# A change to a kernel

A Trainium2 kernel in raw Bass. Each change is traced through the code before it is run; then its result is given, and at the end why.

## The kernel

This version passes the check below. Parts that the changes do not touch are left out, as marked.

~~~python
from contextlib import ExitStack
import concourse.bass as bass
from concourse import mybir
from concourse.alu_op_type import AluOpType as ALU
ACT = mybir.ActivationFunctionType
AX = mybir.AxisListType
F32 = mybir.dt.float32
F32R = mybir.dt.float32r
BF16 = mybir.dt.bfloat16
I32 = mybir.dt.int32
P = 128
WARM_UP = 6
EPS = 1e-6
EXPONENT_BITS = 0x7F800000
F8_LEAST_NORMAL = 2.0 ** -6
F8_ROUNDER = 1.5 * 2.0 ** 20
F8_LARGEST = 464.0
BF16_OVERFLOW = 7.319348e35
def adaln_ffn(nc, x, cond, rms_w, wg_W, wg_b, gg_W, gg_b, W1, b1, W2, b2, W3, b3,
              ffn_kernel, input_scale, kernel_scale, ffn_bias, out):
    B, S, H = x.shape
    E, _, M = W1.shape
    G = gg_W.shape[0]
    T = B * S // P
    HT = T // 2
    N = HT * P
    MT = M // P
    U = 2 * E
    PB = P // B
    assert (H, B, MT, N, G, E) == (P, 2, 2, 512, 32, 8)
    LOOP_FROM, LOOP_TURNS = 4, 2
    LOOP_END = LOOP_FROM + 4 * LOOP_TURNS
    x_tokens = x.rearrange("b (q t) h -> (b q) t h", t=T)
    out_tokens = out.rearrange("b (q t) h -> (b q) t h", t=T)
    TAIL = {U - 4: (E - 2, 0), U - 3: (E - 1, 0), U - 2: (E - 2, 1), U - 1: (E - 1, 1)}
    def place(u):
        expert, half = TAIL.get(u, (u // 2, u % 2))
        return expert, expert % 2, half, u % 2
    def loop_place(i, n):
        return i * 2 + n // 2, n // 2 % 2, n % 2, n % 2
    def wait(engine, sem, value):
        if not isinstance(value, int) or value > 0:
            engine.wait_ge(sem, value)
    with ExitStack() as ctx:
        def sb(name, shape, dt):
            return ctx.enter_context(nc.sbuf_tensor(name, shape, dt))
        def sem(name):
            return ctx.enter_context(nc.semaphore(name))
        x_tok = sb("x_tok", [P, T, H], F32)
# ... lines 50 to 52 left out
        w_raw = [sb("w1_raw", [P, 2, 1, M], F32), sb("w2_raw", [P, 2, MT, M], F32), sb("w3_raw", [P, 2, MT, H], F32)]
        w_hi = [sb("w1_hi", [P, 2, 1, M], F32R), sb("w2_hi", [P, 2, MT, M], F32R), sb("w3_hi", [P, 2, MT, H], F32R)]
        w_lo = [sb("w1_lo", [P, 2, 1, M], F32R), sb("w2_lo", [P, 2, MT, M], F32R), sb("w3_lo", [P, 2, MT, H], F32R)]
# ... lines 56 to 58 left out
        b3_sb = sb("b3_sb", [E, H], F32)
# ... lines 60 to 95 left out
        cw_T = sb("cw_T", [E, T * P], F32)
        cw_row = sb("cw_row", [1, E, T * P], F32)
        cw_bc = sb("cw_bc", [P, E, T * P], F32)
        s_in = sb("s_in", [P, 1], F32)
        s_k = sb("s_k", [P, 1], F32)
        s_hi = sb("s_hi", [P, 2], F32R)
        s_lo = sb("s_lo", [P, 2], F32)
        inv = sb("inv", [P, 2], F32)
        inv_hi = sb("inv_hi", [P, 2], F32R)
        inv_rest = sb("inv_rest", [P, 2], F32)
        inv_err = sb("inv_err", [P, 2], F32)
        inv_lo = sb("inv_lo", [P, 2], F32)
        one = sb("one", [P, 2], F32)
        s_both = sb("s_both", [P, 1], F32)
        k_raw = sb("k_raw", [P, H], BF16)
        k_q = sb("k_q", [P, H], BF16)
        bias_bc = sb("bias_bc", [P, H], BF16)
# ... lines 113 to 115 left out
        q_a = sb("q_a", [P, 2, N], F32)
        q_v = sb("q_v", [P, 2, N], F32)
        q_m = sb("q_m", [P, 2, N], I32)
        q_r = sb("q_r", [P, 2, N], F32)
        q_s = sb("q_s", [P, 2, N], F32)
        cond_q = sb("cond_q", [P, 2, N], BF16)
        nan_q = sb("nan_q", [P, 2, N], BF16)
        k_nan = sb("k_nan", [P, H], BF16)
        y_bf = sb("y_bf", [P, 2, N], BF16)
        y_biased = sb("y_biased", [P, 2, N], BF16)
        y_out = sb("y_out", [P, 2, N], F32)
        def bank(name):
            return ctx.enter_context(nc.psum_tensor(name, [P, N], F32))
        acc = [bank("acc0"), bank("acc1")]
# ... lines 130 to 135 left out
        genre_loaded = sem("genre_loaded")
        bias_loaded = sem("bias_loaded")
        b3_loaded = sem("b3_loaded")
        ffn_loaded = sem("ffn_loaded")
        ffn_bias_loaded = sem("ffn_bias_loaded")
        warm_ready = sem("warm_ready")
        zeroed = sem("zeroed")
# ... lines 143 to 159 left out
        cwT_ps = sem("cwT_ps")
        cwT_ready = sem("cwT_ready")
        cw_row_loaded = sem("cw_row_loaded")
        cw_bc_ready = sem("cw_bc_ready")
        w_hi_ready = [sem(f"w{l + 1}_hi_ready") for l in range(3)]
        w_lo_ready = [sem(f"w{l + 1}_lo_ready") for l in range(3)]
# ... lines 166 to 178 left out
        k_q_ready = sem("k_q_ready")
        first_mixed = sem("first_mixed")
        scales_ready = sem("scales_ready")
# ... lines 182 to 184 left out
        QUOTIENT, ROUNDED = 3, 7
# ... lines 186 to 189 left out
        stored = sem("stored")
        PIECES = ((0, 0, N), (1, 0, N // 2), (1, N // 2, N))
        OUT_ORDER = ((0, 0, N, 1), (1, 0, N // 2, 1), (1, N // 2, N, 2))
# ... lines 193 to 195 left out
        def _(sp):
            def load_weights(l, expert, slot):
                W = (W1, W2, W3)[l]
                src = W[expert:expert + 1, :, :] if isinstance(expert, int) else W[bass.ds(expert, 1), :, :]
                sp.dma_start(w_raw[l][:, slot, :, :], src.rearrange("e (k p) n -> p (e k) n", p=P))\
                    .then_inc(w_loaded[l][slot], 16)
            sp.dma_start(x_tok[:, 0:HT, :], x_tokens[:, 0:HT, :]).then_inc(x_loaded[0], 16)
            load_weights(0, 0, 0)
            sp.dma_start(x_tok[:, HT:T, :], x_tokens[:, HT:T, :]).then_inc(x_loaded[1], 16)
            sp.dma_start(bias_rows[0:E * MT, :], b1.rearrange("e (m p) -> (e m) p", p=P)).then_inc(bias_loaded, 16)
            sp.dma_start(bias_rows[E * MT:2 * E * MT, :], b2.rearrange("e (m p) -> (e m) p", p=P)).then_inc(bias_loaded, 16)
            load_weights(1, 0, 0)
            load_weights(0, 1, 1)
            load_weights(2, 0, 0)
            load_weights(1, 1, 1)
            load_weights(2, 1, 1)
            with sp.Fori(0, (E - 2) // 2) as i:
                for slot in range(2):
                    for l in (0, 1, 2):
                        sp.wait_ge(w_lo_ready[l], i * 2 + (slot + 1))
                        load_weights(l, i * 2 + (2 + slot), slot)
            for h, c0, c1, n in OUT_ORDER:
                t0, t1 = h * HT + c0 // P, h * HT + c1 // P
                sp.wait_ge(y_out_ready[h], n)
                sp.dma_start(out_tokens[:, t0:t1, :], y_out[:, h, c0:c1].rearrange("p (t f) -> p t f", f=H))\
                    .then_inc(stored, 16)
            sp.wait_ge(stored, 16 * len(PIECES))
        @block.gpsimd
        def _(pool):
# ... lines 225 to 230 left out
            for e in range(E):
                pool.memset(order[:, :, e:e + 1], float(E - e)).then_inc(consts_ready, 1)
            pool.dma_start(condT[:, :], cond.rearrange("b g -> g b"), allow_slow_non_contiguous=True).then_inc(genre_loaded, 16)
            pool.dma_start(genre_rhs[0:G, :], gg_W).then_inc(genre_loaded, 16)
            pool.dma_start(genre_rhs[G:G + 1, :], wg_b.rearrange("(o e) -> o e", o=1)).then_inc(genre_loaded, 16)
            pool.dma_start(genre_rhs[G + 1:G + 2, :], gg_b.rearrange("(o e) -> o e", o=1)).then_inc(genre_loaded, 16)
            def low_part(l, expert, slot):
                pool.wait_ge(w_hi_ready[l], expert + 1)
                pool.tensor_tensor(w_lo[l][:, slot, :, :], w_raw[l][:, slot, :, :],
                                   w_hi[l][:, slot, :, :].bitcast(F32), ALU.subtract).then_inc(w_lo_ready[l], 1)
            low_part(0, 0, 0)
            pool.wait_ge(x_loaded[1], 16)
            part = x_tok[:, HT:T, :]
            pool.tensor_tensor(x_sq[:, HT:T, :], part, part, ALU.mult).then_inc(x_sq_ready, 1)
            low_part(1, 0, 0)
            pool.wait_ge(consts_ready, 2)
            pool.wait_ge(var_ready, 1)
            pool.tensor_tensor(inv_rms[:, :], var_eps[:, :], minus_half[:, :], ALU.pow).then_inc(inv_rms_ready, 1)
            low_part(0, 1, 1)
            pool.dma_start(b3_sb[:, :], b3).then_inc(b3_loaded, 16)
            pool.dma_start(k_raw[:, :], ffn_kernel).then_inc(ffn_loaded, 16)
            pool.dma_start(s_in[:, :], input_scale.partition_broadcast(P)).then_inc(ffn_loaded, 16)
            pool.dma_start(s_k[:, :], kernel_scale.partition_broadcast(P)).then_inc(ffn_loaded, 16)
            pool.dma_start(bias_bc[:, :], ffn_bias.partition_broadcast(P)).then_inc(ffn_bias_loaded, 16)
            low_part(1, 1, 1)
            low_part(0, 2, 0)
            low_part(2, 0, 0)
            pool.wait_ge(cwT_ready, 2)
            pool.dma_start(cw_row[0:1, :, :], cw_T[:, :]).then_inc(cw_row_loaded, 16)
            low_part(1, 2, 0)
            pool.wait_ge(cw_row_loaded, 16)
            pool.partition_broadcast(cw_bc[:, 1, :], cw_row[0:1, 1, :], P).then_inc(cw_bc_ready, 1)
            pool.partition_broadcast(cw_bc[:, 0, :], cw_row[0:1, 0, :], P).then_inc(cw_bc_ready, 1)
            pool.partition_broadcast(cw_bc[:, 2, :], cw_row[0:1, 2, :], P).then_inc(cw_bc_ready, 1)
            low_part(0, 3, 1)
            low_part(2, 1, 1)
            pool.partition_broadcast(cw_bc[:, 3, :], cw_row[0:1, 3, :], P).then_inc(cw_bc_ready, 1)
            low_part(1, 3, 1)
            for e in range(4, E):
                pool.partition_broadcast(cw_bc[:, e, :], cw_row[0:1, e, :], P).then_inc(cw_bc_ready, 1)
            with pool.Fori(0, LOOP_TURNS) as i:
                for s in range(LOOP_FROM, LOOP_FROM + 4):
                    k, slot = i * 2 + s // 2, s // 2 % 2
# ... lines 274 to 280 left out
            pool.wait_ge(qr_ready, 1)
            pool.tensor_tensor(q_s[:, 0, :], q_v[:, 0, :], q_r[:, 0, :], ALU.add).then_inc(qs_ready, 1)
            pool.wait_ge(qs_ready, 1)
            pool.tensor_tensor(cond_q[:, 0, :], q_s[:, 0, :], q_r[:, 0, :], ALU.subtract).then_inc(cond_q_ready, 1)
        @block.scalar
        def _(act):
            act.dma_start(wg_raw[:, :], wg_W).then_inc(gate_w_loaded, 16)
            act.dma_start(rms_col[:, :], rms_w.rearrange("(p o) -> p o", o=1)).then_inc(gate_w_loaded, 16)
            def high_part(l, expert, nth, slot):
                act.wait_ge(w_loaded[l][slot], nth * 16)
                if not isinstance(expert, int) or expert >= 2:
                    used, per_expert = ((z1_ready, 2 * MT), (z2_ready, 2 * MT), (l3_done, 2))[l]
                    act.wait_ge(used, (expert - 1) * per_expert)
                act.activation(w_hi[l][:, slot, :, :], w_raw[l][:, slot, :, :], ACT.Copy).then_inc(w_hi_ready[l], 1)
            def relu1(u, bias_count, at):
                _, w_slot, _, slot = at
                act.wait_ge(bias_slot_ready, bias_count)
                wait(act, h1_lo_ready, u - 1)
                for m in range(MT):
                    act.wait_ge(z1_ready, u * 2 + (m + 1))
                    act.activation(h1[:, slot, m, :], z1[m][:, :], ACT.Relu, bias=bias_slot[:, w_slot, 0, m:m + 1])\
                        .then_inc(h1_ready, 1)
                act.wait_ge(h1_ready, u * 2 + 2)
                wait(act, z2_ready, u * 2 - 2)
                act.activation(h1_hi[:, slot, :, :], h1[:, slot, :, :], ACT.Copy).then_inc(h1_hi_ready, 1)
            def relu2(u, at):
                _, w_slot, _, slot = at
                if isinstance(u, int) and u < 4:
                    wait(act, h2_lo_ready, u - 1)
                else:
                    act.wait_ge(h2_scaled, u - 3)
                for m in range(MT):
                    act.wait_ge(z2_ready, u * 2 + (m + 1))
                    act.activation(h2[:, slot, m, :], z2[m][:, :], ACT.Relu, bias=bias_slot[:, w_slot, 1, m:m + 1])\
                        .then_inc(h2_ready, 1)
            high_part(0, 0, 1, 0)
            for h in range(2):
                act.wait_ge(xT_ready, h + 1)
                act.activation(x_hi[:, h, :], misc[h][:, :], ACT.Copy).then_inc(x_hi_ready, 1)
            high_part(1, 0, 1, 0)
            relu1(0, 1, place(0))
            high_part(0, 1, 1, 1)
            act.wait_ge(shifted_ready, 1)
            act.activation(prob[:, :, :], shifted[:, :, :], ACT.Exp).then_inc(prob_ready, 1)
            relu1(1, 1, place(1))
            high_part(1, 1, 1, 1)
            relu2(0, place(0))
            high_part(0, 2, 2, 0)
            high_part(2, 0, 1, 0)
            act.wait_ge(cwT_ps, 2)
            act.activation(cw_T[:, N:2 * N], acc[1][0:E, :], ACT.Copy).then_inc(cwT_ready, 1)
            for s in range(1, LOOP_FROM):
                relu1(s + 1, (s + 1) // 2 + 1, place(s + 1))
                relu2(s, place(s))
# ... lines 335 to 349 left out
            for s in range(LOOP_END, U):
                if s + 1 < U:
                    relu1(s + 1, E, place(s + 1))
                relu2(s, place(s))
                if s in (U - 4, U - 2):
                    expert = E - 2 + (s - (U - 4)) // 2
                    high_part(2, expert, expert // 2 + 1, expert % 2)
            def nan_marks(h, c0, c1, n):
                act.wait_ge(qv_ready if h == 0 else piece_chain[n - 1], 1 if h == 0 else QUOTIENT)
                act.activation(nan_q[:, h, c0:c1], q_v[:, h, c0:c1], ACT.Copy, scale=BF16_OVERFLOW).then_inc(nan_ready[h], 1)
            act.wait_ge(cond_ready, 1)
            act.activation(q_a[:, 0, :], cond_out[:, 0, :], ACT.Copy, scale=inv_lo[:, 0:1]).then_inc(qa_ready, 1)
            for h, c0, c1, n in OUT_ORDER:
                nan_marks(h, c0, c1, n)
            for h, c0, c1, n in OUT_ORDER:
                act.wait_ge(y_ps[h], n)
                act.activation(y_bf[:, h, c0:c1], y_bank[h, c0][:, 0:c1 - c0], ACT.Copy, scale=s_both[:, 0:1])\
                    .then_inc(y_bf_ready[h], 1)
        @block.vector
        def _(dve):
            count = [0]
            def link(instruction):
                count[0] += 1
                instruction.then_inc(dve_chain, 1)
                dve.wait_ge(dve_chain, count[0])
            def per_token(v):
                return v[:, :].unsqueeze(2).to_broadcast([P, T, E])
            def x_low(h):
                dve.wait_ge(x_hi_ready, h + 1)
                dve.tensor_tensor(x_lo[:, h, :], misc[h][:, :], x_hi[:, h, :].bitcast(F32), ALU.subtract)\
                    .then_inc(x_lo_ready, 1)
            dve.memset(warm[:, :], 0.0).then_inc(warm_ready, 1)
            dve.memset(zeros[:, :], 0.0).then_inc(warm_ready, 1)
            dve.memset(one[:, :], 1.0).then_inc(warm_ready, 1)
            dve.wait_ge(x_loaded[0], 16)
            link(dve.tensor_tensor(x_sq[:, 0:HT, :], x_tok[:, 0:HT, :], x_tok[:, 0:HT, :], ALU.mult))
            x_low(0)
            dve.reduce_sum(sum_sq[:, 0:HT], x_sq[:, 0:HT, :], AX.X).then_inc(x_sq_ready, 1)
            dve.wait_ge(gate_w_loaded, 32)
            link(dve.tensor_scalar(wg_scaled[:, :], wg_raw[:, :], rms_col[:, 0:1], None, ALU.mult))
            link(dve.tensor_copy(wg_hi[:, :], wg_scaled[:, :]))
            dve.tensor_tensor(wg_lo[:, :], wg_scaled[:, :], wg_hi[:, :].bitcast(F32), ALU.subtract).then_inc(wg_split, 1)
            x_low(1)
            dve.wait_ge(bias_cols_ps, 1)
            link(dve.tensor_copy(bias_cols[:, :, :, :].rearrange("p l e m -> p (l e m)"), z2[0][:, 0:2 * E * MT]))
            def load_bias_slot(expert, slot):
                src = bias_cols[:, :, expert:expert + 1, :] if isinstance(expert, int) else bias_cols[:, :, bass.ds(expert, 1), :]
                dve.tensor_scalar(bias_slot[:, slot, :, :], src.rearrange("p l o m -> p l (o m)"), 1.0, None, ALU.mult)\
                    .then_inc(bias_slot_ready, 1)
            load_bias_slot(0, 0)
            dve.wait_ge(x_sq_ready, 2)
            link(dve.reduce_sum(sum_sq[:, HT:T], x_sq[:, HT:T, :], AX.X))
            dve.tensor_scalar(var_eps[:, :], sum_sq[:, :], 1.0 / H, EPS, ALU.mult, ALU.add).then_inc(var_ready, 1)
            dve.wait_ge(consts_ready, 2)
            dve.wait_ge(genre_loaded, 64)
# ... lines 405 to 407 left out
            load_bias_slot(1, 1)
            def h1_low(u, at):
                slot = at[3]
                dve.wait_ge(h1_hi_ready, u + 1)
                dve.tensor_tensor(h1_lo[:, slot, :, :], h1[:, slot, :, :], h1_hi[:, slot, :, :].bitcast(F32),
                                  ALU.subtract).then_inc(h1_lo_ready, 1)
            dve.wait_ge(gate_bias_ps, 1)
            dve.tensor_copy(gate_bias[:, :], z2[1][:, 0:E]).then_inc(gate_bias_ready, 1)
            dve.wait_ge(inv_rms_ready, 1)
            dve.wait_ge(logits_ps, 1)
# ... lines 418 to 422 left out
            link(dve.reduce_max(top[:, :], logits[:, :, :], AX.X))
            dve.tensor_tensor(shifted[:, :, :], logits[:, :, :], per_token(top), ALU.subtract).then_inc(shifted_ready, 1)
            dve.wait_ge(consts_ready, 2 + E)
            def choose(of, largest, chosen):
                link(dve.tensor_tensor(ties[:, :, :], of[:, :, :], per_token(largest), ALU.is_equal))
                link(dve.tensor_tensor(ties[:, :, :], ties[:, :, :], order[:, :, :], ALU.mult))
                link(dve.reduce_max(first_of[:, :], ties[:, :, :], AX.X))
                link(dve.tensor_tensor(chosen[:, :, :], ties[:, :, :], per_token(first_of), ALU.is_equal))
            choose(logits, top, chosen1)
            h1_low(0, place(0))
            link(dve.scalar_tensor_tensor(rest[:, :, :], chosen1[:, :, :], -3.0e38, logits[:, :, :], ALU.mult, ALU.add))
            link(dve.reduce_max(second[:, :], rest[:, :, :], AX.X))
            choose(rest, second, chosen2)
            link(dve.tensor_tensor(chosen1[:, :, :], chosen1[:, :, :], chosen2[:, :, :], ALU.add))
            dve.wait_ge(prob_ready, 1)
            link(dve.reduce_sum(prob_sum[:, :], prob[:, :, :], AX.X))
            dve.tensor_tensor(cw[:, :, :], prob[:, :, :], chosen1[:, :, :], ALU.mult)
            link(dve.reciprocal(prob_inv[:, :], prob_sum[:, :]))
            dve.tensor_tensor(cw[:, :, :], cw[:, :, :], per_token(prob_inv), ALU.mult).then_inc(cw_ready, 1)
            h1_low(1, place(1))
            dve.wait_ge(cwT_ps, 1)
            dve.tensor_copy(cw_T[:, 0:N], acc[0][0:E, :]).then_inc(cwT_ready, 1)
            def split_h2(u, at):
                expert, _, half, slot = at
                src = h2[:, slot, :, :]
                dve.wait_ge(h2_ready, u * 2 + 2)
                if not isinstance(expert, int) or expert > 0:
                    dve.wait_ge(cw_bc_ready, 1 if isinstance(expert, int) and expert == 1 else expert + 1)
                    which = slice(expert, expert + 1) if isinstance(expert, int) else bass.ds(expert, 1)
                    mix = cw_bc[:, which, half * N:(half + 1) * N].to_broadcast([P, MT, N])
                    dve.wait_ge(h2_lo_ready, u)
                    dve.tensor_tensor(h2_cw[:, :, :], h2[:, slot, :, :], mix, ALU.mult).then_inc(h2_scaled, 1)
                    dve.wait_ge(h2_scaled, u - 1)
                    dve.wait_ge(l3_done, u - 1)
                    src = h2_cw[:, :, :]
                dve.tensor_copy(h2_hi[:, slot, :, :], src).then_inc(h2_hi_ready, 1)
                dve.wait_ge(h2_hi_ready, u + 1)
                dve.tensor_tensor(h2_lo[:, slot, :, :], src, h2_hi[:, slot, :, :].bitcast(F32),
                                  ALU.subtract).then_inc(h2_lo_ready, 1)
            def mix_first(h):
                dve.wait_ge(l3_done, h + 1)
                dve.wait_ge(cw_bc_ready, 2)
                dve.tensor_tensor(first_mix[:, h, :], misc[h][:, :], cw_bc[:, 0, h * N:(h + 1) * N], ALU.mult)\
                    .then_inc(first_mixed, 1)
            h1_low(2, place(2))
            split_h2(0, place(0))
            dve.wait_ge(ffn_loaded, 48)
            dve.wait_ge(warm_ready, 3)
            for c, s in enumerate((s_in, s_k)):
                col = slice(c, c + 1)
                dve.tensor_copy(s_hi[:, col], s[:, :])
                link(dve.reciprocal(inv[:, col], s[:, :]))
                dve.tensor_tensor(s_lo[:, col], s[:, :], s_hi[:, col].bitcast(F32), ALU.subtract)
                link(dve.tensor_copy(inv_hi[:, col], inv[:, col]))
                link(dve.tensor_tensor(inv_rest[:, col], inv[:, col], inv_hi[:, col].bitcast(F32), ALU.subtract))
                for n, (a, b) in enumerate(((s_hi, inv_hi), (s_hi, inv_rest), (s_lo, inv_hi), (s_lo, inv_rest))):
                    a_part = a[:, col].bitcast(F32) if a is s_hi else a[:, col]
                    b_part = b[:, col].bitcast(F32) if b is inv_hi else b[:, col]
                    before = one if n == 0 else inv_err
                    link(dve.scalar_tensor_tensor(inv_err[:, col], a_part, b_part, before[:, col], ALU.mult,
                                                  ALU.subtract if n == 0 else ALU.add))
                link(dve.tensor_tensor(inv_err[:, col], inv_err[:, col], inv[:, col], ALU.mult))
                link(dve.tensor_tensor(inv_lo[:, col], inv_rest[:, col], inv_err[:, col], ALU.subtract))
            dve.tensor_tensor(s_both[:, :], s_in[:, :], s_k[:, :], ALU.mult).then_inc(scales_ready, 1)
            def low_quotient(a, v_lo, c):
                return dve.tensor_scalar(v_lo, a, inv_lo[:, c:c + 1], None, ALU.mult)
            def quotient(a, v_lo, v, c):
                return dve.scalar_tensor_tensor(v, a, inv_hi[:, c:c + 1].bitcast(F32), v_lo, ALU.mult, ALU.add)
            def exponent(v, m):
                return dve.tensor_scalar(m, v.bitcast(I32), EXPONENT_BITS, None, ALU.bitwise_and)
            def rounder(m, r):
                return dve.tensor_scalar(r, m.bitcast(F32), F8_LEAST_NORMAL, F8_ROUNDER, ALU.max, ALU.mult)
            k_a, k_v, k_m, k_r, k_s = (a[:, 0, 0:H] for a in (q_a, q_v, q_m, q_r, q_s))
            link(low_quotient(k_raw[:, :], k_a, 1))
            link(quotient(k_raw[:, :], k_a, k_v, 1))
            dve.tensor_scalar(k_nan[:, :], k_v, BF16_OVERFLOW, None, ALU.mult)
            link(exponent(k_v, k_m))
            link(rounder(k_m, k_r))
            link(dve.tensor_tensor(k_s, k_v, k_r, ALU.add))
            dve.tensor_tensor(k_s, k_s, k_r, ALU.subtract)
            link(dve.tensor_scalar(k_nan[:, :], k_nan[:, :], 0.0, None, ALU.mult))
            dve.tensor_tensor(k_q[:, :], k_s, k_nan[:, :], ALU.add).then_inc(k_q_ready, 1)
            def biases_due(k, slot):
                dve.wait_ge(h2_ready, k * 4)
                load_bias_slot(k + 1, slot)
            biases_due(1, 0)
            h1_low(3, place(3))
            split_h2(1, place(1))
            h1_low(4, place(4))
            split_h2(2, place(2))
            mix_first(0)
            with dve.Fori(0, LOOP_TURNS) as i:
                for s in range(LOOP_FROM, LOOP_FROM + 4):
                    if s % 2 == 0:
                        biases_due(i * 2 + s // 2, (s // 2 + 1) % 2)
                    h1_low(i * 4 + (s + 1), loop_place(i, s + 1))
                    split_h2(i * 4 + (s - 1), loop_place(i, s - 1))
            biases_due(E - 2, 1)
            for s in range(LOOP_END, U):
                if s + 1 < U:
                    h1_low(s + 1, place(s + 1))
                split_h2(s - 1, place(s - 1))
                if s == LOOP_END:
                    mix_first(1)
            u = U - 1
            expert, _, half, slot = place(u)
            dve.wait_ge(l3_done, u - 1)
            dve.wait_ge(h2_lo_ready, u)
            for m in range(MT):
                dve.wait_ge(h2_ready, u * 2 + m + 1)
                dve.tensor_tensor(h2_cw[:, m, :], h2[:, slot, m, :], cw_bc[:, expert, half * N:(half + 1) * N],
                                  ALU.mult).then_inc(h2_scaled, 1)
                dve.wait_ge(h2_scaled, u - 1 + m)
                dve.tensor_copy(h2_hi[:, slot, m, :], h2_cw[:, m, :]).then_inc(h2_hi_ready, 1)
# ... lines 537 to 539 left out
            def mixture(h, c0, c1):
                return dve.tensor_tensor(cond_out[:, h, c0:c1], acc[h][:, c0:c1], first_mix[:, h, c0:c1], ALU.add)
            ends = PIECES[1:]
            done = [0] * len(ends)
            def by_turns(stage, extra=None):
                for n, (_, c0, c1) in enumerate(ends):
                    if done[n]:
                        dve.wait_ge(piece_chain[n], done[n])
                    stage(slice(c0, c1)).then_inc(piece_chain[n], 1)
                    done[n] += 1
# ... lines 550 to 567 left out
            by_turns(lambda c: dve.tensor_tensor(cond_q[:, 1, c], q_s[:, 1, c], q_r[:, 1, c], ALU.subtract))
            dve.wait_ge(ffn_bias_loaded, 16)
            for h, c0, c1, n in OUT_ORDER:
                nt = (c1 - c0) // P
                t0 = h * HT + c0 // P
                dve.wait_ge(y_bf_ready[h], n)
                link(dve.tensor_tensor(y_biased[:, h, c0:c1].rearrange("p (t f) -> p t f", f=H),
                                       y_bf[:, h, c0:c1].rearrange("p (t f) -> p t f", f=H),
                                       bias_bc[:, :].unsqueeze(1).to_broadcast([P, nt, H]), ALU.add))
                dve.tensor_tensor(y_out[:, h, c0:c1], y_biased[:, h, c0:c1],
                                  x_tok[:, t0:t0 + nt, :].rearrange("p t f -> p (t f)"), ALU.add)\
                    .then_inc(y_out_ready[h], 1)
        @block.tensor
        def _(pe):
            pe.wait_ge(warm_ready, 1)
            for _ in range(WARM_UP):
                pe.matmul(z1[1][:, :], warm[:, 0:P], warm[:, :], start=True, stop=True)
            pe.wait_ge(ident_ready, 1)
            def transpose_x(h):
                pe.wait_ge(x_loaded[h], 16)
                for c in range(HT):
                    last = pe.transpose(misc[h][:, c * P:(c + 1) * P], x_tok[:, h * HT + c, :], ident[:, :])
                last.then_inc(xT_ready, 1)
            def products(bank, parts, start, stop):
                n, passes = 0, 3 * len(parts)
                for wh, wl, mh, ml in parts:
                    for a, b in ((wh, mh), (wh, ml), (wl, mh)):
                        last = pe.matmul(bank, a, b, start=start and n == 0, stop=stop and n == passes - 1)
                        n += 1
                return last
            def layer1(u, at, new_expert):
                expert, w_slot, half, _ = at
                if new_expert:
                    pe.wait_ge(w_lo_ready[0], expert + 1)
                for m in range(MT):
                    wait(pe, h1_ready, u * 2 + (m - 1))
                    cols = slice(m * P, (m + 1) * P)
                    products(z1[m][:, :], [(w_hi[0][:, w_slot, 0, cols], w_lo[0][:, w_slot, 0, cols],
                                            x_hi[:, half, :], x_lo[:, half, :])], True, True).then_inc(z1_ready, 1)
            def layer2(u, at, new_expert):
                expert, w_slot, _, slot = at
                if new_expert:
                    pe.wait_ge(w_lo_ready[1], expert + 1)
                pe.wait_ge(h1_lo_ready, u + 1)
                for m in range(MT):
                    wait(pe, h2_ready, u * 2 + (m - 1))
                    cols = slice(m * P, (m + 1) * P)
                    products(z2[m][:, :], [(w_hi[1][:, w_slot, k, cols], w_lo[1][:, w_slot, k, cols],
                                            h1_hi[:, slot, k, :], h1_lo[:, slot, k, :]) for k in range(MT)],
                             True, True).then_inc(z2_ready, 1)
            def layer3(u, at, new_expert, stop=False):
                expert, w_slot, half, slot = at
                first = isinstance(expert, int) and expert == 0
                if new_expert:
                    pe.wait_ge(w_lo_ready[2], expert + 1)
                pe.wait_ge(h2_lo_ready, u + 1)
                products((misc if first else acc)[half][:, :],
                         [(w_hi[2][:, w_slot, k, :], w_lo[2][:, w_slot, k, :],
                           h2_hi[:, slot, k, :], h2_lo[:, slot, k, :]) for k in range(MT)],
                         first, first or stop).then_inc(l3_done, 1)
# ... lines 628 to 642 left out
            pe.wait_ge(genre_lhs_ready, 2)
            pe.matmul(z2[1][:, 0:E], genre_lhs[:, :], genre_rhs[:, :], start=True, stop=True).then_inc(gate_bias_ps, 1)
            layer1(1, place(1), False)
            pe.wait_ge(bias_slot_ready, 1)
            pe.wait_ge(gate_bias_ready, 1)
            layer2(0, place(0), True)
            layer1(2, place(2), True)
            layer2(1, place(1), False)
            pe.wait_ge(cw_ready, 1)
            for h in range(2):
                for c in range(HT):
                    last = pe.transpose(acc[h][0:E, c * P:(c + 1) * P], cw[:, h * HT + c, :], ident[:, :])
                last.then_inc(cwT_ps, 1)
            for s in range(2, LOOP_FROM):
                layer1(s + 1, place(s + 1), s % 2 == 1)
                layer2(s, place(s), s % 2 == 0)
                layer3(s - 2, place(s - 2), s % 2 == 0)
            pe.wait_ge(b3_loaded, 16)
            pe.wait_ge(cwT_ready, 2)
            for h in range(2):
                pe.matmul(acc[h][:, :], b3_sb[:, :], cw_T[:, h * N:(h + 1) * N], start=True, stop=False)
            with pe.Fori(0, LOOP_TURNS) as i:
                for s in range(LOOP_FROM, LOOP_FROM + 4):
                    layer1(i * 4 + (s + 1), loop_place(i, s + 1), s % 2 == 1)
                    layer2(i * 4 + s, loop_place(i, s), s % 2 == 0)
                    layer3(i * 4 + (s - 2), loop_place(i, s - 2), s % 2 == 0)
            for s in range(LOOP_END, U):
                if s + 1 < U:
                    layer1(s + 1, place(s + 1), s == LOOP_END)
                layer2(s, place(s), s in (LOOP_END, LOOP_END + 1))
                layer3(s - 2, place(s - 2), s in (LOOP_END, LOOP_END + 2, LOOP_END + 3), stop=place(s - 2)[0] == E - 1)
            layer3(U - 2, place(U - 2), False)
            _, w_slot, half, slot = place(U - 1)
            for k in range(MT):
                pe.wait_ge(last_lo_ready, k + 1)
                last = products(acc[half][:, :], [(w_hi[2][:, w_slot, k, :], w_lo[2][:, w_slot, k, :],
                                                   h2_hi[:, slot, k, :], h2_lo[:, slot, k, :])], False, k == MT - 1)
            last.then_inc(l3_done, 1)
            pe.wait_ge(k_q_ready, 1)
            pe.wait_ge(first_mixed, 2)
            pe.wait_ge(warm_ready, 2)
            for h, c0, c1, n in OUT_ORDER:
                pe.wait_ge(cond_q_ready if h == 0 else piece_chain[n - 1], 1 if h == 0 else ROUNDED)
                pe.wait_ge(nan_ready[h], n)
                bank = y_bank[h, c0]
# ... lines 688 to 692 left out
INPUTS = ["x", "cond_256", "L0_cond_rms_w", "L0_cond_wg_W", "L0_cond_wg_b", "L0_cond_gg_W", "L0_cond_gg_b",
          "L0_cond_W1", "L0_cond_b1", "L0_cond_W2", "L0_cond_b2", "L0_cond_W3", "L0_cond_b3",
          "L0_ffn_kernel", "L0_ffn_input_scale", "L0_ffn_kernel_scale", "L0_ffn_bias"]
def kernel(**inputs):
# ... lines 697 to 701 left out
    for name in INPUTS:
        a = np.ascontiguousarray(inputs[name])
        arrays[f"in_{name}_dram"] = a
        args.append(nc.dram_tensor(f"in_{name}_dram", a.shape, mybir.dt.from_np(a.dtype), kind="ExternalInput").ap())
    args.append(nc.dram_tensor("out_0_dram", inputs["x"].shape, F32, kind="ExternalOutput").ap())
# ... lines 707 to 710 left out
~~~

## The check

Each version is built for the chip and then run in the instruction-level simulator with its race detector on. The run must end, and the outputs must be finite and agree with the reference within bounds. A version can fail by a data race, a semaphore race, a deadlock, NaN or inf, wrong values, a read of memory that it has not written, or a refusal by the build. The simulator fills memory that was never written with NaN and refuses most reads of bytes that still belong to an earlier tile.

## Change 1, to the kernel above

~~~diff
--- before.py
+++ after.py
@@ -96,13 +96,13 @@
         cw_T = sb("cw_T", [E, T * P], F32)
         cw_row = sb("cw_row", [1, E, T * P], F32)
         cw_bc = sb("cw_bc", [P, E, T * P], F32)
-        s_in = sb("s_in", [P, 1], F32)
-        s_k = sb("s_k", [P, 1], F32)
+        scales = sb("scales", [P, 2], F32)
         s_hi = sb("s_hi", [P, 2], F32R)
         s_lo = sb("s_lo", [P, 2], F32)
         inv = sb("inv", [P, 2], F32)
         inv_hi = sb("inv_hi", [P, 2], F32R)
         inv_rest = sb("inv_rest", [P, 2], F32)
+        inv_part = sb("inv_part", [P, 2], F32)
         inv_err = sb("inv_err", [P, 2], F32)
         inv_lo = sb("inv_lo", [P, 2], F32)
         one = sb("one", [P, 2], F32)
@@ -120,10 +120,11 @@
         q_s = sb("q_s", [P, 2, N], F32)
         cond_q = sb("cond_q", [P, 2, N], BF16)
         nan_q = sb("nan_q", [P, 2, N], BF16)
+        k_a, k_v, k_r, k_s = (sb(n, [P, H], F32) for n in ("k_a", "k_v", "k_r", "k_s"))
+        k_m = sb("k_m", [P, H], I32)
         k_nan = sb("k_nan", [P, H], BF16)
         y_bf = sb("y_bf", [P, 2, N], BF16)
         y_biased = sb("y_biased", [P, 2, N], BF16)
-        y_out = sb("y_out", [P, 2, N], F32)
         def bank(name):
             return ctx.enter_context(nc.psum_tensor(name, [P, N], F32))
         acc = [bank("acc0"), bank("acc1")]
@@ -136,7 +137,12 @@
         genre_loaded = sem("genre_loaded")
         bias_loaded = sem("bias_loaded")
         b3_loaded = sem("b3_loaded")
-        ffn_loaded = sem("ffn_loaded")
+        scales_loaded = sem("scales_loaded")
+        kernel_loaded = sem("kernel_loaded")
+        inv_ready = sem("inv_ready")
+        pool_chain = sem("pool_chain")
+        k_v_ready = sem("k_v_ready")
+        k_chain = sem("k_chain")
         ffn_bias_loaded = sem("ffn_bias_loaded")
         warm_ready = sem("warm_ready")
         zeroed = sem("zeroed")
@@ -209,16 +215,26 @@
             load_weights(2, 0, 0)
             load_weights(1, 1, 1)
             load_weights(2, 1, 1)
-            with sp.Fori(0, (E - 2) // 2) as i:
+            sp.dma_start(b3_sb[:, :], b3).then_inc(b3_loaded, 16)
+            sp.dma_start(scales[:, 0:1], input_scale.partition_broadcast(P)).then_inc(scales_loaded, 16)
+            sp.dma_start(scales[:, 1:2], kernel_scale.partition_broadcast(P)).then_inc(scales_loaded, 16)
+            sp.dma_start(k_raw[:, :], ffn_kernel).then_inc(kernel_loaded, 16)
+            sp.dma_start(bias_bc[:, :], ffn_bias.partition_broadcast(P)).then_inc(ffn_bias_loaded, 16)
+            def reload_weights(expert, slot):
+                for l in range(3):
+                    sp.wait_ge(w_lo_ready[l], expert - 1)
+                    load_weights(l, expert, slot)
+            reload_weights(2, 0)
+            reload_weights(3, 1)
+            sp.wait_ge(cwT_ready, 2)
+            sp.dma_start(cw_row[0:1, :, :], cw_T[:, :]).then_inc(cw_row_loaded, 16)
+            with sp.Fori(0, (E - 4) // 2) as i:
                 for slot in range(2):
-                    for l in (0, 1, 2):
-                        sp.wait_ge(w_lo_ready[l], i * 2 + (slot + 1))
-                        load_weights(l, i * 2 + (2 + slot), slot)
+                    reload_weights(i * 2 + (4 + slot), slot)
             for h, c0, c1, n in OUT_ORDER:
                 t0, t1 = h * HT + c0 // P, h * HT + c1 // P
                 sp.wait_ge(y_out_ready[h], n)
-                sp.dma_start(out_tokens[:, t0:t1, :], y_out[:, h, c0:c1].rearrange("p (t f) -> p t f", f=H))\
-                    .then_inc(stored, 16)
+                sp.dma_start(out_tokens[:, t0:t1, :], x_tok[:, t0:t1, :]).then_inc(stored, 16)
             sp.wait_ge(stored, 16 * len(PIECES))
         @block.gpsimd
         def _(pool):
@@ -238,7 +254,6 @@
                 pool.wait_ge(w_hi_ready[l], expert + 1)
                 pool.tensor_tensor(w_lo[l][:, slot, :, :], w_raw[l][:, slot, :, :],
                                    w_hi[l][:, slot, :, :].bitcast(F32), ALU.subtract).then_inc(w_lo_ready[l], 1)
-            low_part(0, 0, 0)
             pool.wait_ge(x_loaded[1], 16)
             part = x_tok[:, HT:T, :]
             pool.tensor_tensor(x_sq[:, HT:T, :], part, part, ALU.mult).then_inc(x_sq_ready, 1)
@@ -247,27 +262,46 @@
             pool.wait_ge(var_ready, 1)
             pool.tensor_tensor(inv_rms[:, :], var_eps[:, :], minus_half[:, :], ALU.pow).then_inc(inv_rms_ready, 1)
             low_part(0, 1, 1)
-            pool.dma_start(b3_sb[:, :], b3).then_inc(b3_loaded, 16)
-            pool.dma_start(k_raw[:, :], ffn_kernel).then_inc(ffn_loaded, 16)
-            pool.dma_start(s_in[:, :], input_scale.partition_broadcast(P)).then_inc(ffn_loaded, 16)
-            pool.dma_start(s_k[:, :], kernel_scale.partition_broadcast(P)).then_inc(ffn_loaded, 16)
-            pool.dma_start(bias_bc[:, :], ffn_bias.partition_broadcast(P)).then_inc(ffn_bias_loaded, 16)
             low_part(1, 1, 1)
             low_part(0, 2, 0)
             low_part(2, 0, 0)
-            pool.wait_ge(cwT_ready, 2)
-            pool.dma_start(cw_row[0:1, :, :], cw_T[:, :]).then_inc(cw_row_loaded, 16)
+            pool_count = [0]
+            def link(instruction):
+                pool_count[0] += 1
+                instruction.then_inc(pool_chain, 1)
+                pool.wait_ge(pool_chain, pool_count[0])
+            pool.wait_ge(inv_ready, 1)
+            pool.wait_ge(warm_ready, 3)
+            link(pool.tensor_copy(s_hi[:, :], scales[:, :]))
+            link(pool.tensor_copy(inv_hi[:, :], inv[:, :]))
+            pool.tensor_tensor(s_lo[:, :], scales[:, :], s_hi[:, :].bitcast(F32), ALU.subtract)
+            link(pool.tensor_tensor(inv_rest[:, :], inv[:, :], inv_hi[:, :].bitcast(F32), ALU.subtract))
+            before = one[:, :]
+            for a in (s_hi[:, :].bitcast(F32), s_lo[:, :]):
+                for b in (inv_hi[:, :].bitcast(F32), inv_rest[:, :]):
+                    link(pool.tensor_tensor(inv_part[:, :], a, b, ALU.mult))
+                    link(pool.tensor_tensor(inv_err[:, :], before, inv_part[:, :], ALU.subtract))
+                    before = inv_err[:, :]
+            link(pool.tensor_tensor(inv_err[:, :], inv_err[:, :], inv[:, :], ALU.mult))
+            pool.tensor_tensor(inv_lo[:, :], inv_rest[:, :], inv_err[:, :], ALU.add).then_inc(scales_ready, 1)
+            pool.tensor_tensor(s_both[:, :], scales[:, 0:1], scales[:, 1:2], ALU.mult).then_inc(scales_ready, 1)
+            def broadcast(e):
+                pool.partition_broadcast(cw_bc[:, e, :], cw_row[0:1, e, :], P).then_inc(cw_bc_ready, 1)
             low_part(1, 2, 0)
             pool.wait_ge(cw_row_loaded, 16)
-            pool.partition_broadcast(cw_bc[:, 1, :], cw_row[0:1, 1, :], P).then_inc(cw_bc_ready, 1)
-            pool.partition_broadcast(cw_bc[:, 0, :], cw_row[0:1, 0, :], P).then_inc(cw_bc_ready, 1)
-            pool.partition_broadcast(cw_bc[:, 2, :], cw_row[0:1, 2, :], P).then_inc(cw_bc_ready, 1)
+            broadcast(1)
+            broadcast(0)
             low_part(0, 3, 1)
             low_part(2, 1, 1)
-            pool.partition_broadcast(cw_bc[:, 3, :], cw_row[0:1, 3, :], P).then_inc(cw_bc_ready, 1)
+            broadcast(2)
             low_part(1, 3, 1)
-            for e in range(4, E):
-                pool.partition_broadcast(cw_bc[:, e, :], cw_row[0:1, e, :], P).then_inc(cw_bc_ready, 1)
+            for e in range(3, E):
+                broadcast(e)
+            pool.wait_ge(scales_ready, 1)
+            pool.wait_ge(kernel_loaded, 16)
+            link(pool.tensor_scalar(k_a[:, :], k_raw[:, :], inv_lo[:, 1:2], None, ALU.mult))
+            link(pool.tensor_scalar(k_v[:, :], k_raw[:, :], inv_hi[:, 1:2].bitcast(F32), None, ALU.mult))
+            pool.tensor_tensor(k_v[:, :], k_v[:, :], k_a[:, :], ALU.add).then_inc(k_v_ready, 1)
             with pool.Fori(0, LOOP_TURNS) as i:
                 for s in range(LOOP_FROM, LOOP_FROM + 4):
                     k, slot = i * 2 + s // 2, s // 2 % 2
@@ -320,15 +354,13 @@
             high_part(1, 0, 1, 0)
             relu1(0, 1, place(0))
             high_part(0, 1, 1, 1)
+            relu1(1, 1, place(1))
             act.wait_ge(shifted_ready, 1)
             act.activation(prob[:, :, :], shifted[:, :, :], ACT.Exp).then_inc(prob_ready, 1)
-            relu1(1, 1, place(1))
+            relu2(0, place(0))
             high_part(1, 1, 1, 1)
-            relu2(0, place(0))
             high_part(0, 2, 2, 0)
             high_part(2, 0, 1, 0)
-            act.wait_ge(cwT_ps, 2)
-            act.activation(cw_T[:, N:2 * N], acc[1][0:E, :], ACT.Copy).then_inc(cwT_ready, 1)
             for s in range(1, LOOP_FROM):
                 relu1(s + 1, (s + 1) // 2 + 1, place(s + 1))
                 relu2(s, place(s))
@@ -351,12 +383,13 @@
                 if s + 1 < U:
                     relu1(s + 1, E, place(s + 1))
                 relu2(s, place(s))
-                if s in (U - 4, U - 2):
-                    expert = E - 2 + (s - (U - 4)) // 2
+                if s in (U - 4, U - 3):
+                    expert = E - 2 + s - (U - 4)
                     high_part(2, expert, expert // 2 + 1, expert % 2)
             def nan_marks(h, c0, c1, n):
                 act.wait_ge(qv_ready if h == 0 else piece_chain[n - 1], 1 if h == 0 else QUOTIENT)
                 act.activation(nan_q[:, h, c0:c1], q_v[:, h, c0:c1], ACT.Copy, scale=BF16_OVERFLOW).then_inc(nan_ready[h], 1)
+            act.wait_ge(scales_ready, 2)
             act.wait_ge(cond_ready, 1)
             act.activation(q_a[:, 0, :], cond_out[:, 0, :], ACT.Copy, scale=inv_lo[:, 0:1]).then_inc(qa_ready, 1)
             for h, c0, c1, n in OUT_ORDER:
@@ -383,6 +416,9 @@
             dve.memset(one[:, :], 1.0).then_inc(warm_ready, 1)
             dve.wait_ge(x_loaded[0], 16)
             link(dve.tensor_tensor(x_sq[:, 0:HT, :], x_tok[:, 0:HT, :], x_tok[:, 0:HT, :], ALU.mult))
+            dve.wait_ge(w_hi_ready[0], 1)
+            dve.tensor_tensor(w_lo[0][:, 0, :, :], w_raw[0][:, 0, :, :], w_hi[0][:, 0, :, :].bitcast(F32),
+                              ALU.subtract).then_inc(w_lo_ready[0], 1)
             x_low(0)
             dve.reduce_sum(sum_sq[:, 0:HT], x_sq[:, 0:HT, :], AX.X).then_inc(x_sq_ready, 1)
             dve.wait_ge(gate_w_loaded, 32)
@@ -411,6 +447,7 @@
                 dve.wait_ge(h1_hi_ready, u + 1)
                 dve.tensor_tensor(h1_lo[:, slot, :, :], h1[:, slot, :, :], h1_hi[:, slot, :, :].bitcast(F32),
                                   ALU.subtract).then_inc(h1_lo_ready, 1)
+            h1_low(0, place(0))
             dve.wait_ge(gate_bias_ps, 1)
             dve.tensor_copy(gate_bias[:, :], z2[1][:, 0:E]).then_inc(gate_bias_ready, 1)
             dve.wait_ge(inv_rms_ready, 1)
@@ -429,9 +466,9 @@
                 link(dve.reduce_max(first_of[:, :], ties[:, :, :], AX.X))
                 link(dve.tensor_tensor(chosen[:, :, :], ties[:, :, :], per_token(first_of), ALU.is_equal))
             choose(logits, top, chosen1)
-            h1_low(0, place(0))
             link(dve.scalar_tensor_tensor(rest[:, :, :], chosen1[:, :, :], -3.0e38, logits[:, :, :], ALU.mult, ALU.add))
             link(dve.reduce_max(second[:, :], rest[:, :, :], AX.X))
+            h1_low(1, place(1))
             choose(rest, second, chosen2)
             link(dve.tensor_tensor(chosen1[:, :, :], chosen1[:, :, :], chosen2[:, :, :], ALU.add))
             dve.wait_ge(prob_ready, 1)
@@ -439,9 +476,11 @@
             dve.tensor_tensor(cw[:, :, :], prob[:, :, :], chosen1[:, :, :], ALU.mult)
             link(dve.reciprocal(prob_inv[:, :], prob_sum[:, :]))
             dve.tensor_tensor(cw[:, :, :], cw[:, :, :], per_token(prob_inv), ALU.mult).then_inc(cw_ready, 1)
-            h1_low(1, place(1))
-            dve.wait_ge(cwT_ps, 1)
-            dve.tensor_copy(cw_T[:, 0:N], acc[0][0:E, :]).then_inc(cwT_ready, 1)
+            dve.wait_ge(scales_loaded, 32)
+            dve.reciprocal(inv[:, :], scales[:, :]).then_inc(inv_ready, 1)
+            for h in range(2):
+                dve.wait_ge(cwT_ps, h + 1)
+                dve.tensor_copy(cw_T[:, h * N:(h + 1) * N], acc[h][0:E, :]).then_inc(cwT_ready, 1)
             def split_h2(u, at):
                 expert, _, half, slot = at
                 src = h2[:, slot, :, :]
@@ -464,26 +503,6 @@
                 dve.wait_ge(cw_bc_ready, 2)
                 dve.tensor_tensor(first_mix[:, h, :], misc[h][:, :], cw_bc[:, 0, h * N:(h + 1) * N], ALU.mult)\
                     .then_inc(first_mixed, 1)
-            h1_low(2, place(2))
-            split_h2(0, place(0))
-            dve.wait_ge(ffn_loaded, 48)
-            dve.wait_ge(warm_ready, 3)
-            for c, s in enumerate((s_in, s_k)):
-                col = slice(c, c + 1)
-                dve.tensor_copy(s_hi[:, col], s[:, :])
-                link(dve.reciprocal(inv[:, col], s[:, :]))
-                dve.tensor_tensor(s_lo[:, col], s[:, :], s_hi[:, col].bitcast(F32), ALU.subtract)
-                link(dve.tensor_copy(inv_hi[:, col], inv[:, col]))
-                link(dve.tensor_tensor(inv_rest[:, col], inv[:, col], inv_hi[:, col].bitcast(F32), ALU.subtract))
-                for n, (a, b) in enumerate(((s_hi, inv_hi), (s_hi, inv_rest), (s_lo, inv_hi), (s_lo, inv_rest))):
-                    a_part = a[:, col].bitcast(F32) if a is s_hi else a[:, col]
-                    b_part = b[:, col].bitcast(F32) if b is inv_hi else b[:, col]
-                    before = one if n == 0 else inv_err
-                    link(dve.scalar_tensor_tensor(inv_err[:, col], a_part, b_part, before[:, col], ALU.mult,
-                                                  ALU.subtract if n == 0 else ALU.add))
-                link(dve.tensor_tensor(inv_err[:, col], inv_err[:, col], inv[:, col], ALU.mult))
-                link(dve.tensor_tensor(inv_lo[:, col], inv_rest[:, col], inv_err[:, col], ALU.subtract))
-            dve.tensor_tensor(s_both[:, :], s_in[:, :], s_k[:, :], ALU.mult).then_inc(scales_ready, 1)
             def low_quotient(a, v_lo, c):
                 return dve.tensor_scalar(v_lo, a, inv_lo[:, c:c + 1], None, ALU.mult)
             def quotient(a, v_lo, v, c):
@@ -492,38 +511,44 @@
                 return dve.tensor_scalar(m, v.bitcast(I32), EXPONENT_BITS, None, ALU.bitwise_and)
             def rounder(m, r):
                 return dve.tensor_scalar(r, m.bitcast(F32), F8_LEAST_NORMAL, F8_ROUNDER, ALU.max, ALU.mult)
-            k_a, k_v, k_m, k_r, k_s = (a[:, 0, 0:H] for a in (q_a, q_v, q_m, q_r, q_s))
-            link(low_quotient(k_raw[:, :], k_a, 1))
-            link(quotient(k_raw[:, :], k_a, k_v, 1))
-            dve.tensor_scalar(k_nan[:, :], k_v, BF16_OVERFLOW, None, ALU.mult)
-            link(exponent(k_v, k_m))
-            link(rounder(k_m, k_r))
-            link(dve.tensor_tensor(k_s, k_v, k_r, ALU.add))
-            dve.tensor_tensor(k_s, k_s, k_r, ALU.subtract)
-            link(dve.tensor_scalar(k_nan[:, :], k_nan[:, :], 0.0, None, ALU.mult))
-            dve.tensor_tensor(k_q[:, :], k_s, k_nan[:, :], ALU.add).then_inc(k_q_ready, 1)
             def biases_due(k, slot):
                 dve.wait_ge(h2_ready, k * 4)
                 load_bias_slot(k + 1, slot)
+            split_h2(0, place(0))
+            h1_low(2, place(2))
             biases_due(1, 0)
+            split_h2(1, place(1))
             h1_low(3, place(3))
-            split_h2(1, place(1))
+            split_h2(2, place(2))
             h1_low(4, place(4))
-            split_h2(2, place(2))
             mix_first(0)
             with dve.Fori(0, LOOP_TURNS) as i:
                 for s in range(LOOP_FROM, LOOP_FROM + 4):
                     if s % 2 == 0:
                         biases_due(i * 2 + s // 2, (s // 2 + 1) % 2)
+                    split_h2(i * 4 + (s - 1), loop_place(i, s - 1))
                     h1_low(i * 4 + (s + 1), loop_place(i, s + 1))
-                    split_h2(i * 4 + (s - 1), loop_place(i, s - 1))
             biases_due(E - 2, 1)
-            for s in range(LOOP_END, U):
-                if s + 1 < U:
-                    h1_low(s + 1, place(s + 1))
-                split_h2(s - 1, place(s - 1))
-                if s == LOOP_END:
-                    mix_first(1)
+            split_h2(LOOP_END - 1, place(LOOP_END - 1))
+            h1_low(LOOP_END + 1, place(LOOP_END + 1))
+            mix_first(1)
+            dve.wait_ge(k_v_ready, 1)
+            exponent(k_v[:, :], k_m[:, :]).then_inc(k_chain, 1)
+            dve.tensor_scalar(k_nan[:, :], k_v[:, :], BF16_OVERFLOW, None, ALU.mult).then_inc(k_chain, 1)
+            split_h2(LOOP_END, place(LOOP_END))
+            dve.wait_ge(k_chain, 2)
+            rounder(k_m[:, :], k_r[:, :]).then_inc(k_chain, 1)
+            dve.tensor_scalar(k_nan[:, :], k_nan[:, :], 0.0, None, ALU.mult).then_inc(k_chain, 1)
+            h1_low(LOOP_END + 2, place(LOOP_END + 2))
+            dve.wait_ge(k_chain, 4)
+            dve.tensor_tensor(k_s[:, :], k_v[:, :], k_r[:, :], ALU.add).then_inc(k_chain, 1)
+            split_h2(LOOP_END + 1, place(LOOP_END + 1))
+            dve.wait_ge(k_chain, 5)
+            dve.tensor_tensor(k_a[:, :], k_s[:, :], k_r[:, :], ALU.subtract).then_inc(k_chain, 1)
+            h1_low(LOOP_END + 3, place(LOOP_END + 3))
+            dve.wait_ge(k_chain, 6)
+            dve.tensor_tensor(k_q[:, :], k_a[:, :], k_nan[:, :], ALU.add).then_inc(k_q_ready, 1)
+            split_h2(LOOP_END + 2, place(LOOP_END + 2))
             u = U - 1
             expert, _, half, slot = place(u)
             dve.wait_ge(l3_done, u - 1)
@@ -574,8 +599,8 @@
                 link(dve.tensor_tensor(y_biased[:, h, c0:c1].rearrange("p (t f) -> p t f", f=H),
                                        y_bf[:, h, c0:c1].rearrange("p (t f) -> p t f", f=H),
                                        bias_bc[:, :].unsqueeze(1).to_broadcast([P, nt, H]), ALU.add))
-                dve.tensor_tensor(y_out[:, h, c0:c1], y_biased[:, h, c0:c1],
-                                  x_tok[:, t0:t0 + nt, :].rearrange("p t f -> p (t f)"), ALU.add)\
+                x_part = x_tok[:, t0:t0 + nt, :]
+                dve.tensor_tensor(x_part, x_part, y_biased[:, h, c0:c1].rearrange("p (t f) -> p t f", f=H), ALU.add)\
                     .then_inc(y_out_ready[h], 1)
         @block.tensor
         def _(pe):
@@ -647,31 +672,32 @@
             pe.wait_ge(gate_bias_ready, 1)
             layer2(0, place(0), True)
             layer1(2, place(2), True)
-            layer2(1, place(1), False)
             pe.wait_ge(cw_ready, 1)
             for h in range(2):
                 for c in range(HT):
                     last = pe.transpose(acc[h][0:E, c * P:(c + 1) * P], cw[:, h * HT + c, :], ident[:, :])
                 last.then_inc(cwT_ps, 1)
+            layer2(1, place(1), False)
+            layer3(0, place(0), True)
             for s in range(2, LOOP_FROM):
                 layer1(s + 1, place(s + 1), s % 2 == 1)
                 layer2(s, place(s), s % 2 == 0)
-                layer3(s - 2, place(s - 2), s % 2 == 0)
-            pe.wait_ge(b3_loaded, 16)
-            pe.wait_ge(cwT_ready, 2)
-            for h in range(2):
-                pe.matmul(acc[h][:, :], b3_sb[:, :], cw_T[:, h * N:(h + 1) * N], start=True, stop=False)
+                if s == 3:
+                    pe.wait_ge(b3_loaded, 16)
+                    pe.wait_ge(cwT_ready, 2)
+                    for h in range(2):
+                        pe.matmul(acc[h][:, :], b3_sb[:, :], cw_T[:, h * N:(h + 1) * N], start=True, stop=False)
+                layer3(s - 1, place(s - 1), s % 2 == 1)
             with pe.Fori(0, LOOP_TURNS) as i:
                 for s in range(LOOP_FROM, LOOP_FROM + 4):
                     layer1(i * 4 + (s + 1), loop_place(i, s + 1), s % 2 == 1)
                     layer2(i * 4 + s, loop_place(i, s), s % 2 == 0)
-                    layer3(i * 4 + (s - 2), loop_place(i, s - 2), s % 2 == 0)
+                    layer3(i * 4 + (s - 1), loop_place(i, s - 1), s % 2 == 1)
             for s in range(LOOP_END, U):
                 if s + 1 < U:
                     layer1(s + 1, place(s + 1), s == LOOP_END)
                 layer2(s, place(s), s in (LOOP_END, LOOP_END + 1))
-                layer3(s - 2, place(s - 2), s in (LOOP_END, LOOP_END + 2, LOOP_END + 3), stop=place(s - 2)[0] == E - 1)
-            layer3(U - 2, place(U - 2), False)
+                layer3(s - 1, place(s - 1), s in (LOOP_END + 1, LOOP_END + 2), stop=place(s - 1)[0] == E - 1)
             _, w_slot, half, slot = place(U - 1)
             for k in range(MT):
                 pe.wait_ge(last_lo_ready, k + 1)
~~~

### Trace

1. The diff in order.
 - `s_in`/`s_k` become `scales[P, 2]`; `inv_part`, `k_a`, `k_v`, `k_r`, `k_s` and `k_m` are new; `y_out` goes.
 - `ffn_loaded` splits into `scales_loaded` and `kernel_loaded`; `inv_ready`, `pool_chain`, `k_v_ready` and `k_chain` are new.
 - SP takes the loads of `b3_sb`, the scales, `k_raw` and `bias_bc`, unrolls two reloads, issues the `cw_row` DMA after them, loops over the other reloads, and stores from `x_tok`.
 - Pool drops `low_part(0, 0, 0)` and the DMAs that SP takes, gains the inverse chain, reorders the broadcasts and computes `k_v`.
 - ACT reorders Exp, `relu2(0)` and `high_part(1, 1)`, drops its `cw_T` copy, moves a late `high_part(2)`, and waits on `scales_ready`.
 - DVE gains the first `w_lo[0]`, moves `h1_low`/`split_h2`, makes `inv` and both `cw_T` halves, and spreads the kernel quantization over `k_chain`.
 - PE moves layer 3 one step earlier and moves the `acc` transposes and b3 matmuls.

2. New SP DMAs: do they cast? The Trainium skill says that a casting DMA is SWDGE only. `scales` and `b3_sb` are F32, `k_raw` and `bias_bc` BF16. The input dtypes come from `setup_inputs`, which is not printed, so no refusal can be read from these lines. None of the five DMAs waits on anything; each has a fresh destination.

3. First `w_lo[0]` on DVE. Its inputs: `dve.wait_ge(w_hi_ready[0], 1)` follows ACT's `high_part(0, 0, 1, 0)`, which itself waited on `w_loaded`. Can Pool's later increment meet a wait for 1 in its place? Pool's next `w_lo_ready[0]` increment is `low_part(0, 1, 1)`, after `pool.wait_ge(var_ready, 1)`. DVE issues the `var_ready` instruction after this subtract on its strict FIFO queue, with chain waits between. The value 1 is therefore DVE's and the value 2 Pool's.

4. Can the first DVE steps advance? `h1_low(0)` needs `h1_hi_ready` 1 from `relu1(0)`, which needs `bias_slot_ready` 1, set earlier by `load_bias_slot(0, 0)`, and layer 1 of unit 0. Part of PE's opening (628 to 642) is left out; nothing printed makes that layer depend on a later DVE step. `h1_low(1)` needs `relu1(1)`, which ACT now runs before it waits on `shifted_ready`. PE's layer1(1) waits for `h1_ready` 1 and 2, both from `relu1(0)`. These steps progress.

5. PE and the routing. `layer2(0)` needs `h1_lo_ready` 1 and `gate_bias_ready`; `layer1(2)` needs `w_lo_ready[0]` 2 from Pool. `cw_ready` needs `prob_ready`, from Exp after `relu1(1)`. Then come the eight transposes, DVE's `inv`, and both `cw_T` copies, giving `cwT_ready` 2. No circle here.

6. Pool's inverse chain. It waits on `inv_ready` 1, and DVE makes `inv` after `scales_loaded` 32, so both scale columns are ordered for Pool. `one` is covered by `warm_ready` 3. `inv_part` is rewritten only after its linked reader. The sign holds: error = 1 − s·inv, then `inv_rest` plus error·inv, where the old code subtracted the opposite error. All operands are in SBUF, legal for Pool.

7. SP's reloads, by hand. `reload_weights(2, 0)` waits for `w_lo_ready[l]` ≥ 1.
 - l = 0: DVE's subtract supplies it.
 - l = 1: Pool's `low_part(1, 0, 0)` supplies it.
 - l = 2: Pool's `low_part(2, 0, 0)`, which follows `low_part(0, 2, 0)`. That one needs the l = 0 load SP has already issued and ACT's `high_part(0, 2, 2, 0)`, which needs `z1_ready` 4. It arrives.

8. `reload_weights(3, 1)` waits for `w_lo_ready[l]` ≥ 2.
 - l = 0: `low_part(0, 1, 1)` has supplied it.
 - l = 1: `low_part(1, 1, 1)` has supplied it.
 - l = 2: the count is 1 after `low_part(2, 0, 0)`. Which Pool instruction makes it 2? Only `low_part(2, 1, 1)`; the loop's own low parts come later still on Pool.

9. Where does Pool stand by then? After the inverse chain its order is `low_part(1, 2, 0)`, `pool.wait_ge(cw_row_loaded, 16)`, `broadcast(1)`, `broadcast(0)`, `low_part(0, 3, 1)`, `low_part(2, 1, 1)`. Who increments `cw_row_loaded`? Pool's own DMA is removed; the replacement is SP's `sp.dma_start(cw_row[0:1, :, :], cw_T[:, :]).then_inc(cw_row_loaded, 16)`. In SP's program that stands after `reload_weights(3, 1)`.
 SP waits for `w_lo_ready[2]` 2, which lies behind Pool's `cw_row_loaded` wait; Pool waits for 16, which lies behind SP's wait. Neither increment can occur.

10. Could another engine break the circle? DVE's only increment in that family is on `w_lo_ready[0]`. ACT and PE increment neither semaphore in printed lines. In the old order Pool issued the `cw_row` DMA itself, so SP's reload wait for `w_lo_ready[2]` 2 did not stand ahead of it. The removed order was what kept these two streams apart.

11. What follows on the others: DVE's `split_h2(2)` is for expert 1 and waits for `cw_bc_ready` 1, which Pool never gives. PE then stops in layer 3 at unit 2, and ACT after it. SP never reaches its stores.

12. The remaining places, briefly. The `k_chain` steps wait 2, 4, 5 and 6 in DVE order, and `k_v_ready` orders `inv_lo` for DVE through Pool's `scales_ready` wait. Storing from `x_tok` is ordered by `y_out_ready`. ACT's moved `high_part(2)` waits for `l3_done` 10 and 12, which the shifted layer 3 would have to supply. All of this lies past the stop.

13. Is any fault met before the stop? The early accesses of steps 2 to 7 show none: new buffers are written before their reads, and the mixed `w_lo_ready[0]` producers are ordered. The circle of steps 8 and 9 depends on no timing and occurs on every schedule. The forecast is a deadlock between SP and Pool over `w_lo_ready[2]` and `cw_row_loaded`.

Verdict before the run: it deadlocks (chance of passing: 3 in 100).

### Result

The version deadlocked.

~~~text
DeadlockException: Deadlock detected!
simulate(): machine quiescent with 19 timeline(s) still parked — deadlock:
  core 0 I-1145: parked on SemWait { wait: SyncWait { sync_type: semaphore, id: 147, ant_name: Some("w3_lo_ready"), wait_mode: sem_ge_imm, wait_value: Some(2), wait_reg: None }, receive_overhead_ns: 12 }
  core 0 I-199: parked on SemWait { wait: SyncWait { sync_type: semaphore, id: 140, ant_name: Some("cw_row_loaded"), wait_mode: sem_ge_imm, wait_value: Some(16), wait_reg: None }, receive_overhead_ns: 35 }
  core 0 I-372: parked on SemWait { wait: SyncWait { sync_type: semaphore, id: 149, ant_name: Some("z1_ready"), wait_mode: sem_ge_reg, wait_value: None, wait_reg: Some("Activation_tmp_369") }, receive_overhead_ns: 8 }
[cut]
~~~

## Trying a fix

Steps 8 and 9 found the circle: I-1145's wait for 2 on w3_lo_ready matches SP's reload_weights(3, 1), and I-199's wait for 16 on cw_row_loaded matches Pool's wait before low_part(2, 1, 1). The cw_row DMA must precede that reload.

~~~diff
--- before.py
+++ after.py
@@ -226,7 +226,7 @@
                     load_weights(l, expert, slot)
             reload_weights(2, 0)
-            reload_weights(3, 1)
             sp.wait_ge(cwT_ready, 2)
             sp.dma_start(cw_row[0:1, :, :], cw_T[:, :]).then_inc(cw_row_loaded, 16)
+            reload_weights(3, 1)
             with sp.Fori(0, (E - 4) // 2) as i:
                 for slot in range(2):
~~~

cwT_ready reaches 2 through routing steps that need no expert 3 weights, so SP can issue the DMA. Pool then passes its wait, SP supplies expert 3's first weights for low_part(0, 3, 1), and low_part(2, 1, 1) can give the awaited 2. No count or allocation changes. The remaining risk is a second fault in the shifted layer 3 or tail, where ACT's left-out high parts matter; their printed waits appear satisfiable. Chance of passing: 85 in 100.

The patched version passed the check.

The run confirms that the new order ends and passes, though not on a chip. It cures the fault, keeping the DMA on SP. Expert 3's l = 0 and 1 reloads now wait for `cwT_ready` as well, which the cure does not need. "must precede that reload" is too wide: with the DMA on SP and Pool's order as it is, only its l = 2 wait must follow. I-1145 is likely PE's `layer3` wait, with SP's semaphore and value. ACT's high parts rested on left-out lines.

## Why change 1 failed

Each stream runs its waits in program order, so every wait written ahead of an increment is a condition for it; this rule comes from the code. In the kernel before the change Pool issued the `cw_row` DMA itself, so SP's reload wait for `w_lo_ready[2]` 2 did not stand before it. The Trainium skill's page on debugging hangs lists an unsatisfiable set of semaphore waits as a cause, so a chip would hang too; not run there.

The trace in hindsight. The forecast was right. Steps 8 and 9 decided it and hold. The message agrees with them, though its `w3_lo_ready` line is likely PE's, which step 11 has stopping in layer 3 at unit 2; SP's own wait would then be in the part of the message that is cut. Step 2 left the DMA dtypes open because `setup_inputs` is not printed; this build got as far as simulation, and the patched version keeps those DMAs. Step 4 rested partly on PE's left-out opening. Step 12 left ACT's moved `high_part(2)` waits open; the patch does not touch them and the patched version passed.

To carry over. When a DMA moves from one engine's stream to another's, list every wait now ahead of it there, and check that none needs an increment that any engine makes only after that DMA has completed, whether it waits for the DMA itself or through other engines.
